# A change to a kernel

A Trainium2 kernel in raw Bass. Each change is traced through the code before it is run; then its result is given, and at the end why.

## The inputs

From the reference program:

~~~python
kernel_name = 'mk_adj_preln_d2_adj_r2_4ad4a1'
~~~

The reference program's inputs, by name, type and shape:

~~~text
x: float32 [16, 512, 384]
adj: float32 [16, 512, 512]
L0_gnn_Wl: float32 [2, 384, 384]
L0_gnn_bl: float32 [2, 384]
L0_gnn_Ws: float32 [2, 384, 384]
L0_gnn_bs: float32 [2, 384]
L0_gnn_Wr: float32 [2, 384, 384]
L0_gnn_br: float32 [2, 384]
L0_gnn_ln_w: float32 [2, 384]
L0_gnn_ln_b: float32 [2, 384]
L1_gnn_W_left: float32 [2, 384, 384]
L1_gnn_W_right: float32 [2, 384, 384]
L1_gnn_W_lin: float32 [2, 384, 384]
L1_gnn_b_lin: float32 [2, 384]
L1_gnn_ln_a: float32 [2, 384]
L1_gnn_ln_b: float32 [2, 384]
~~~

## The kernel

This version passes the check below. Parts that the changes do not touch are left out, as marked.

~~~python
from contextlib import ExitStack
import concourse.bass as bass
from concourse import mybir
ALU = mybir.AluOpType
ACT = mybir.ActivationFunctionType
AX_X = mybir.AxisListType.X
F32 = mybir.dt.float32
F32R = mybir.dt.float32r
P = 128
LAYERS = 4
NORM_EPS, ATT_EPS, SOFT_EPS, EXP_EPS = 1e-5, 1e-10, 1e-12, 1e-3
MIN_COLS = 256
def sections(last):
    out = []
    for l in range(LAYERS):
        ahead = l == LAYERS - 1
        out += [("E", 0, l)] + [("N", 1, 1), ("Z", 1, 1)] * (l == 2) + [("F", 0, l)] + [("X", 1, 0)] * (l == 0)
        out += [("H", 0, l)] + [("Z", 1, 0)] * (l == 0) + [("D", 0, l), ("T", 1, l), ("K", 0, l)] + [("R", 0, l)] * (l % 2)
        out += [("E", 1, l)] + [("X", 0, 0), ("Z", 0, 0)] * (ahead and not last)
        out += [("F", 1, l)] + [("N", 0, 1)] * (l == 1) + [("H", 1, l)] + [("Z", 0, 1)] * (l == 1) + [("D", 1, l)]
        out += [("T", 0, (l + 1) % LAYERS)] * (not (ahead and last)) + [("K", 1, l)] + [("R", 1, l)] * (l % 2)
    return out
AHEAD = [("X", 0, 0), ("Z", 0, 0), ("T", 0, 0)]
SOFT, EXPL, BOTH = (0, 1), (2, 3), (0, 1, 2, 3)
class Signal:
    def __init__(self, ctx, nc, name, keys, step=1, ahead=0):
        self.sem = ctx.enter_context(nc.semaphore(name))
        self.index = {k: n for n, k in enumerate(keys)}
        assert len(self.index) == len(keys)
        self.turn, self.step, self.ahead = len(keys), step, ahead
    def credit(self, eng):
        if self.turn > self.ahead:
            eng.sem_inc(self.sem, (self.turn - self.ahead) * self.step)
    def at(self, it, key, back=0):
        return (it + 1) * (self.turn * self.step) + (self.index[key] + 1 - back) * self.step
def program(nc, x, adj, adj_t, wl, bl, ws, bs, wr, br, ln_w, ln_b, w_left, w_right, w_lin, b_lin, ln_a, ln_b2, norm_t, out):
    G, S, D = x.shape
    NT, NC, PAIRS = S // P, D // P, G // 2
    DX = D + 2
    SCALE = float(D) ** -0.5
    LOOP, LAST = sections(False), sections(True)
    DIAG = NT
    def keys(section, layers, n, loop=LOOP):
        return [(b, l, i) for s, b, l in loop if s == section and l in layers for i in range(n)]
    def jobs_of(s, b, l):
        soft = l in SOFT
        if s == "T":
            return [("T", b, l, c) for c in range(NC)]
        if s == "E" and soft:
            return [("U", b, l, t) for t in range(NT)]
        if s == "E":
            return [("M", b, l, i) for i in range(2 * NC)]
        if s == "F" and soft:
            return [("V", b, l, i) for i in range(2 * NT)]
# ... lines 55 to 65 left out
    jobs = [j for s in LOOP for j in jobs_of(*s)]
    bank_of = {j: n % 8 for n, j in enumerate(jobs)}
    def occupants(order):
        held, before = {}, {}
        for turn in (0, 1):
            for j in [j for s in (LOOP if turn == 0 else order) for j in jobs_of(*s)]:
                before[j] = held.get(bank_of[j])
                held[bank_of[j]] = (j, turn)
        return {j: (k[0], 1 - k[1]) for j, k in before.items() if k}
    V_KEYS = [(b, l, i) for k, b, l, i in jobs if k == "V"]
    with ExitStack() as ctx:
        def sb(name, shape, dt=F32):
            return ctx.enter_context(nc.sbuf_tensor(name, shape, dt))
        def signal(name, k, step=1, ahead=0):
            return Signal(ctx, nc, name, k, step, ahead)
        bank = [ctx.enter_context(nc.psum_tensor(f"bank{i}", [P, 512], F32)) for i in range(8)]
        xs = [sb(f"x{b}", [P, NT, D]) for b in range(2)]
        adjs = [sb(f"adj{b}", [P, NT, S]) for b in range(2)]
        adjt = [sb(f"adjT{b}", [P, NT, S]) for b in range(2)]
        hthi = [sb(f"hThi{b}", [P, NC, S], F32R) for b in range(2)]
        htlo = [sb(f"hTlo{b}", [P, NC, S], F32R) for b in range(2)]
        HRING = 2
# ... lines 88 to 101 left out
        RING = 2
# ... lines 103 to 109 left out
        ident = sb("ident", [P, P])
        m_up = sb("m_up", [P, P])
        m_lo = sb("m_lo", [P, P])
        half = sb("half", [P, 2, NT])
        stats = sb("stats", [P, NT, 6])
        carrier = sb("carrier", [P, 1])
        diag_scratch = sb("diag_scratch", [P, P])
        mv = sb("mv", [P, 2, LAYERS, NT, 2])
        vecs = {k: sb(k, [P, 2, LAYERS, NT]) for k in
                ("rmax", "nmax", "esum", "dsum", "diag", "den", "rec", "rec2", "va", "vb", "root", "rs", "off")}
        xmv = sb("xmv", [P, 2, 2, NT, 2])
        xvec = {k: sb("x" + k, [P, 2, 2, NT]) for k in ("va", "root", "off")}
        x_in = [signal(f"x_in{b}", ["x"], 16, 1) for b in range(2)]
        adj_in = [signal(f"adj_in{b}", ["a"], 16, 1) for b in range(2)]
        adjt_in = [signal(f"adjT_in{b}", ["a"], 16, 1) for b in range(2)]
        w_in = [signal(f"w_in{s}", [1, 2, 3, 0], 16, 1) for s in range(3)]
        bias_in = [signal(f"bias_in{s}", [1, 2, 3, 0] if s == 2 else [1, 0], 16, 1) for s in range(3)]
        gb_in = signal("gb_in", [1, 3], 32)
        gbt_in = ctx.enter_context(nc.semaphore("gbT_in"))
        stored = [signal(f"stored{b}", ["o"], 32) for b in range(2)]
        full = {k: signal("full_" + k, [(b, l, i) for kk, b, l, i in jobs if kk == k], 1, NC * (k == "T"))
                for k in ("T", "U", "M", "V", "HS", "D", "C", "UL", "UR")}
        masks_done = ctx.enter_context(nc.semaphore("masks_done"))
        mask_step = ctx.enter_context(nc.semaphore("mask_step"))
        const_done = ctx.enter_context(nc.semaphore("const_done"))
# ... lines 135 to 178 left out
        affine_done = signal("affine_done", keys("R", BOTH, NT))
        resid_done = signal("resid_done", keys("R", BOTH, NT))
        x_keys = [(b, 0 if s == "X" else 1, t) for s, b, l in LOOP if s in "XN" for t in range(NT)]
        x_one = [(b, 0 if s == "X" else 1) for s, b, l in LOOP if s in "XN"]
        z_one = [(b, ph) for s, b, ph in LOOP if s == "Z"]
        xstats_done = signal("xstats_done", x_keys, 1, NT)
        xaggr_done = signal("xaggr_done", x_keys, 1, NT)
        xva_done = signal("xva_done", x_one, 1, 1)
        xroot_done = signal("xroot_done", x_one, 1, 1)
        xoff_done = signal("xoff_done", z_one, 1, 1)
        xnorm_done = signal("xnorm_done", [(b, ph, t) for b, ph in z_one for t in range(NT)], 1, NT)
        whi_done = [signal(f"whi_done{s}", [1, 2, 3, 0], 1, 1) for s in range(3)]
        wlo_done = [signal(f"wlo_done{s}", [1, 2, 3, 0], 1, 1) for s in range(3)]
        empties = {"T": relu_done, "U": exp_done, "M": mlo_done, "V": biased_done, "HS": hs_done,
                   "D": dlo_done, "UL": left_done, "UR": right_done}
        def w_turn(it, l):
            return it - (l == 0)
        def h_turn(it, b, l):
            return it - ((b, l) == (0, 0))
        def turns(eng, run, own, split_w=None):
            for s in own:
                s.credit(eng)
            for s in AHEAD:
                run(*s, -1, None)
            if split_w:
                for s in range(3):
                    split_w(s, 0, -1)
            with eng.Fori(0, PAIRS - 1) as it:
                for s in LOOP:
                    run(*s, it, False)
            for s in LAST:
                run(*s, PAIRS - 1, True)
        block = ctx.enter_context(nc.Block())
        @block.sync
        def _(sp):
            w_dram = lambda s, l: ((wl, wr, ws) if l < 2 else (w_left, w_right, w_lin))[s][l % 2].rearrange("(c p) o -> p c o", p=P)
            b_dram = lambda s, l: ((bl, br, bs) if l < 2 else (None, None, b_lin))[s][l % 2:l % 2 + 1, :].partition_broadcast(P)
            def load_w(s, l, it):
                sp.dma_start(wraw[:, s], w_dram(s, l)).then_inc(w_in[s].sem, 16)
            def load_bias(s, l):
                sp.dma_start(bias[:, s, :], b_dram(s, l)).then_inc(bias_in[s].sem, 16)
            def load_x(b, pair):
                sp.dma_start(xs[b][:, :, :], x[pair * 2 + b].rearrange("(t p) d -> p t d", p=P)).then_inc(x_in[b].sem, 16)
            def load_adj(b, pair):
                sp.dma_start(adjs[b][:, :, :], adj[pair * 2 + b].rearrange("(t p) s -> p t s", p=P)).then_inc(adj_in[b].sem, 16)
            def load_adjt(b, pair):
                sp.dma_start(adjt[b][:, :, :], adj_t[pair * 2 + b].rearrange("(t p) s -> p t s", p=P)).then_inc(adjt_in[b].sem, 16)
            for s in (*w_in, *bias_in, gb_in, *stored):
                s.credit(sp)
            load_x(0, 0)
            sp.dma_start(gbt[:, :, :, :], norm_t).then_inc(gbt_in, 16)
            load_adj(0, 0)
            for s in range(3):
                load_w(s, 0, -1)
                load_bias(s, 0)
            load_x(1, 0)
            load_adj(1, 0)
            load_adjt(0, 0)
            load_adjt(1, 0)
            def run(s, b, l, it, last):
                nxt = (l + 1) % LAYERS
                if s == "E" and b == 0 and l in (0, 2):
                    prev = it - (l == 0)
                    sp.wait_ge(affine_done.sem, affine_done.at(prev, (1, 3 if l == 0 else 1, NT - 1)))
                    g_, b_ = (ln_w, ln_b) if l == 0 else (ln_a, ln_b2)
                    sp.dma_start(gb[:, 0, :], g_[1:2, :].partition_broadcast(P)).then_inc(gb_in.sem, 16)
                    sp.dma_start(gb[:, 1, :], b_[1:2, :].partition_broadcast(P)).then_inc(gb_in.sem, 16)
                if s == "F" and b == 0:
                    for w in range(3):
                        sp.wait_ge(whi_done[w].sem, whi_done[w].at(w_turn(it, l), l))
                        sp.wait_ge(wlo_done[w].sem, wlo_done[w].at(w_turn(it, l), l))
                        load_w(w, nxt, it)
                if s == "H" and b == 1:
                    if l in SOFT:
                        sp.wait_ge(hs_done.sem, hs_done.at(it, (1, l, NT - 1)))
                    else:
                        sp.wait_ge(biased_done.sem, biased_done.at(it, (1, l, NT - 1)))
                    for w in range(3):
                        if w == 2 or nxt in SOFT:
                            load_bias(w, nxt)
                if s == "R" and l == LAYERS - 1:
                    rows = out[it * 2 + b].rearrange("(t p) d -> p t d", p=P)
                    for h in range(2):
                        half_ = slice(h * NT // 2, (h + 1) * NT // 2)
                        sp.wait_ge(resid_done.sem, resid_done.at(it, (b, l, half_.stop - 1)))
                        sp.dma_start(rows[:, half_, :], n[:, half_, :]).then_inc(stored[b].sem, 16)
                    if not last:
                        load_x(b, it + 1)
                        load_adj(b, it + 1)
                        load_adjt(b, it + 1)
            with sp.Fori(0, PAIRS - 1) as it:
                for s in LOOP:
                    run(*s, it, False)
            for s in LAST:
                run(*s, PAIRS - 1, True)
            for b in range(2):
                sp.wait_ge(stored[b].sem, stored[b].at(PAIRS - 1, "o"))
        @block.tensor
        def _(pe):
            before = {False: occupants(LOOP), True: occupants(LAST)}
            def open_bank(job, it, last):
                if last is not None:
                    (k, b, l, i), turn = before[last][job]
                    s = empties[k] if k != "C" else ctx_done if l in SOFT else ectx_done
                    if not (k == "M" and job[0] in ("UL", "UR")):
                        pe.wait_ge(s.sem, s.at(it - turn, (b, l, i)))
                return bank[bank_of[job]]
            def split_product(dst, terms, ready=None):
                total = 3 * len(terms)
                k = 0
                for n, (shi, slo, rhi, rlo) in enumerate(terms):
                    if ready:
                        ready(n)
                    for a, c in ((shi, rhi), (shi, rlo), (slo, rhi)):
                        ins = pe.matmul(dst, a, c, start=(k == 0), stop=(k == total - 1))
                        k += 1
                return ins
            def wait_h(b, l, it):
                pe.wait_ge(hthi_done.sem, hthi_done.at(h_turn(it, b, l), (b, l, NC - 1)))
                pe.wait_ge(htlo_done.sem, htlo_done.at(h_turn(it, b, l), (b, l, NC - 1)))
            def wait_w(s, l, it):
                pe.wait_ge(whi_done[s].sem, whi_done[s].at(w_turn(it, l), l))
                pe.wait_ge(wlo_done[s].sem, wlo_done[s].at(w_turn(it, l), l))
            def rows_times_w(job, b, t, s, it, last):
                dst = open_bank(job, it, last)
                cols = slice(t * P, (t + 1) * P)
                split_product(dst[:, 0:D], [(hthi[b][:, c, cols], htlo[b][:, c, cols], whi[:, s, c, :], wlo[:, s, c, :])
                                            for c in range(NC)]).then_inc(full[job[0]].sem, 1)
            def run(s, b, l, it, last):
                soft = l in SOFT
                for job in jobs_of(s, b, l):
                    kind, _, _, i = job
                    if kind == "T":
                        if l in (0, 2):
                            pe.wait_ge(xnorm_done.sem, xnorm_done.at(it, (b, l // 2, NT - 1)))
                        else:
                            pe.wait_ge(norm_done.sem, norm_done.at(it, (b, l - 1, NT - 1)))
                        dst = open_bank(job, it, last)
                        for t in range(NT):
                            ins = pe.transpose(dst[:, t * P:(t + 1) * P], n[:, t, i * P:(i + 1) * P], ident[:, :])
                        ins.then_inc(full["T"].sem, 1)
                    if kind == "U":
                        if i == 0:
                            wait_h(b, l, it)
                        cols = slice(i * P, (i + 1) * P)
                        dst = open_bank(job, it, last)
                        split_product(dst[:, :], [(hthi[b][:, c, cols], htlo[b][:, c, cols], hthi[b][:, c, :], htlo[b][:, c, :])
# ... lines 326 to 366 left out
                        ins.then_inc(full["D"].sem, 1)
                    if kind == "C" and soft:
# ... lines 369 to 371 left out
                        def parts_ready(k):
                            a = pairs[k][0]
                            pe.wait_ge(dhi_done.sem, dhi_done.at(it, (b, l, a)))
                            pe.wait_ge(dlo_done.sem, dlo_done.at(it, (b, l, a)))
                            if k == 0:
                                pe.wait_ge(vhi_done.sem, vhi_done.at(it, (b, l, 2 * NT - 1)))
                                pe.wait_ge(vlo_done.sem, vlo_done.at(it, (b, l, 2 * NT - 1)))
                        split_product(dst[:, 0:D], [(athi[:, a, cols], atlo[:, a, cols], vhi[:, v, :], vlo[:, v, :])
                                                    for a, v in pairs], parts_ready if i == 0 else None).then_inc(full["C"].sem, 1)
                    if kind == "C" and not soft:
                        cols = slice(i * P, (i + 1) * P)
                        dst = open_bank(job, it, last)
                        def rows_ready(j):
                            pe.wait_ge(ahi_done.sem, ahi_done.at(it, (b, l, j)))
                            pe.wait_ge(alo_done.sem, alo_done.at(it, (b, l, j)))
                            pe.wait_ge(vhi_done.sem, vhi_done.at(it, (b, l, j)))
                            pe.wait_ge(vlo_done.sem, vlo_done.at(it, (b, l, j)))
                        split_product(dst[:, 0:DX], [(athi[:, j, cols], atlo[:, j, cols], linhi[:, j, :], linlo[:, j, :])
                                                     for j in range(NT)], rows_ready if i == 0 else None).then_inc(full["C"].sem, 1)
            pe.wait_ge(masks_done, 3)
            pe.wait_ge(const_done, 3)
            turns(pe, run, full.values())
        def source_of(kind, b, l, i):
            return bank[bank_of[(kind, b, l, i)]]
        @block.scalar
        def _(act):
            def split_w(s, l, it):
                act.wait_ge(w_in[s].sem, w_in[s].at(it, l))
                act.activation(whi[:, s], wraw[:, s], ACT.Copy).then_inc(whi_done[s].sem, 1)
            def value_hi(b, l, i, it):
                dst = vhi[:, i, :] if l in SOFT else linhi[:, i, 0:D]
                act.wait_ge(biased_done.sem, biased_done.at(it, (b, l, i)))
                act.activation(dst, biased[:, biased_done.index[(b, l, i)] % RING, :], ACT.Copy).then_inc(vhi_done.sem, 1)
            def att_hi(b, l, t, it):
                act.wait_ge(weighted_done.sem, weighted_done.at(it, (b, l, t)))
                act.activation(athi[:, t, :], e[:, t, :], ACT.Copy).then_inc(ahi_done.sem, 1)
            def run(s, b, l, it, last):
                soft = l in SOFT
                if s == "Z":
                    ph = l
                    act.wait_ge(xoff_done.sem, xoff_done.at(it, (b, ph)))
                    if ph == 0:
                        if last is not None and b == 1:
                            act.wait_ge(relu_done.sem, relu_done.at(it - 1, (0, 0, NC - 1)))
                        if last is not None:
                            act.wait_ge(stored[b].sem, stored[b].at(it - b, "o"))
                    for t in range(NT):
                        act.activation(n[:, t, :], xs[b][:, t, :], ACT.Identity, bias=xvec["off"][:, b, ph, t:t + 1],
                                       scale=xvec["root"][:, b, ph, t:t + 1]).then_inc(xnorm_done.sem, 1)
                if s == "T":
                    for c in range(NC):
# ... lines 423 to 443 left out
                if s == "F" and soft:
                    for i in range(2 * NT):
                        value_hi(b, l, i, it)
                if s == "F" and not soft:
                    value_hi(b, l, 0, it)
                    for t in range(NT):
                        act.wait_ge(scores_done.sem, scores_done.at(it, (b, l, t)))
                        act.activation(e[:, t, :], e[:, t, :], ACT.Exp, scale=SCALE).then_inc(exp_done.sem, 1)
                        if t > 0:
                            att_hi(b, l, t - 1, it)
                if s == "H" and not soft:
                    value_hi(b, l, 1, it)
                    att_hi(b, l, NT - 1, it)
# ... lines 457 to 460 left out
                        act.wait_ge(full["D"].sem, full["D"].at(it, (b, l, i)))
                        act.activation(athi[:, i, :], source_of("D", b, l, i)[:, :], ACT.Copy).then_inc(dhi_done.sem, 1)
                if s == "K":
                    if b == 1:
                        k, i = ("HS", NT - 1) if soft else ("V", NT - 1)
                        act.wait_ge(full[k].sem, full[k].at(it, (b, l, i)))
                        for w in range(3):
                            split_w(w, (l + 1) % LAYERS, it)
                    if last and (b, l) == (1, 3):
                        act.wait_ge(stored[0].sem, stored[0].at(it, "o"))
                    if not soft:
                        for t in range(NT):
                            act.wait_ge(rrec_done.sem, rrec_done.at(it, (b, l, t)))
# ... lines 474 to 479 left out
            act.wait_ge(gbt_in, 16)
            turns(act, run, [relu_done, exp_done, vhi_done, dhi_done, mhi_done, ahi_done, ectx_done, norm_done, xnorm_done, *whi_done], split_w)
        @block.vector
        def _(dve):
            def add_bias(b, l, i, it):
                slot = i // NT if l in SOFT else 2
                dve.wait_ge(full["V"].sem, full["V"].at(it, (b, l, i)))
                if i % NT == 0:
                    dve.wait_ge(bias_in[slot].sem, bias_in[slot].at(w_turn(it, l), l))
                dve.wait_ge(vhi_done.sem, vhi_done.at(it, (b, l, i), RING))
                dve.wait_ge(vlo_done.sem, vlo_done.at(it, (b, l, i), RING))
                dve.tensor_tensor(biased[:, biased_done.index[(b, l, i)] % RING, :], source_of("V", b, l, i)[:, 0:D],
                                  bias[:, slot, :], ALU.add).then_inc(biased_done.sem, 1)
            def att_lo(b, l, t, it):
                dve.wait_ge(ahi_done.sem, ahi_done.at(it, (b, l, t)))
                dve.tensor_tensor(atlo[:, t, :], e[:, t, :], athi[:, t, :].bitcast(F32), ALU.subtract).then_inc(alo_done.sem, 1)
            def weigh(b, l, t, it):
                dve.wait_ge(exp_done.sem, exp_done.at(it, (b, l, t)))
                dve.tensor_tensor(e[:, t, :], e[:, t, :], adjt[b][:, t, :], ALU.mult).then_inc(weighted_done.sem, 1)
            def norm_x(b, ph, it):
                for t in range(NT):
                    dve.bn_stats(stats[:, t, :], xs[b][:, t, :]).then_inc(xstats_done.sem, 1)
                dve.wait_ge(xstats_done.sem, xstats_done.at(it, (b, ph, NT - 1)))
                dve.tensor_copy(carrier[:, :], stats[:, NT - 1, 0:1])
                for t in range(NT):
                    dve.bn_aggr(xmv[:, b, ph, t, :], stats[:, t, :]).then_inc(xaggr_done.sem, 1)
                dve.wait_ge(xaggr_done.sem, xaggr_done.at(it, (b, ph, NT - 1)))
                dve.tensor_scalar(xvec["va"][:, b, ph, :], xmv[:, b, ph, :, 1], NORM_EPS, None, ALU.add).then_inc(xva_done.sem, 1)
            def offset_x(b, ph, it):
                dve.wait_ge(xroot_done.sem, xroot_done.at(it, (b, ph)))
                dve.scalar_tensor_tensor(out=xvec["off"][:, b, ph, :], in0=xmv[:, b, ph, :, 0], scalar=-1.0,
                                         in1=xvec["root"][:, b, ph, :], op0=ALU.mult, op1=ALU.mult).then_inc(xoff_done.sem, 1)
            def run(s, b, l, it, last):
                soft = l in SOFT
                v = {k: t[:, b, l, :] for k, t in vecs.items()}
                if s == "X":
                    dve.wait_ge(x_in[b].sem, x_in[b].at(it - b, "x"))
                    norm_x(b, 0, it)
                if s == "T":
                    for c in range(NC):
                        dve.wait_ge(relu_done.sem, relu_done.at(it, (b, l, c)))
                        dve.tensor_copy(hthi[b][:, c, :], htf[:, relu_done.index[(b, l, c)] % HRING, :]).then_inc(hthi_done.sem, 1)
                if s == "E" and soft:
                    for t in range(NT):
                        dve.wait_ge(full["U"].sem, full["U"].at(it, (b, l, t)))
                        dve.tensor_reduce(v["rmax"][:, t:t + 1], source_of("U", b, l, t)[:, :], AX_X, ALU.max).then_inc(max_done.sem, 1)
                        dve.wait_ge(max_done.sem, max_done.at(it, (b, l, t)))
                        dve.tensor_scalar(v["nmax"][:, t:t + 1], v["rmax"][:, t:t + 1], -SCALE, None, ALU.mult).then_inc(nmax_done.sem, 1)
                if s == "E" and not soft:
                    for i in range(2 * NC):
                        dve.wait_ge(mhi_done.sem, mhi_done.at(it, (b, l, i)))
                        dve.tensor_tensor(mlo[:, i, :], source_of("M", b, l, i)[:, :], mhi[:, i, :].bitcast(F32),
                                          ALU.subtract).then_inc(mlo_done.sem, 1)
                if s == "F" and soft:
                    if l == 0:
                        dve.wait_ge(adj_in[b].sem, adj_in[b].at(it - 1, "a"))
                    for i in range(2 * NT):
                        add_bias(b, l, i, it)
                        if i < NT:
                            dve.wait_ge(exp_done.sem, exp_done.at(it, (b, l, i)))
                            dve.tensor_tensor_reduce(e[:, i, :], e[:, i, :], adjs[b][:, i, :], 1.0, 0.0, ALU.mult, ALU.add,
                                                     v["dsum"][:, i:i + 1]).then_inc(masked_done.sem, 1)
                        else:
                            t = i - NT
                            dve.wait_ge(masked_done.sem, masked_done.at(it, (b, l, t)))
# ... lines 545 to 553 left out
                    dve.tensor_tensor(v["rec2"], v["rec"], v["rec"], ALU.mult).then_inc(rec2_done.sem, 1)
                if s == "F" and not soft:
                    add_bias(b, l, 0, it)
                    if l == 2:
# ... lines 558 to 563 left out
                            dve.wait_ge(ahi_done.sem, ahi_done.at(it, (b, l, 0), 1))
                        if t > 0:
                            dve.tensor_tensor(e[:, t, 0:lo], source_of("UL", b, l, t)[:, 0:lo], adjt[b][:, t, 0:lo], ALU.mult)
                        dve.tensor_tensor(lower[:, t, :], source_of("UL", b, l, t)[:, lo:lo + P], upper[:, t, :],
                                          ALU.mult).then_inc(left_done.sem, 1)
                        dve.wait_ge(full["UR"].sem, full["UR"].at(it, (b, l, t)))
                        dve.tensor_tensor(e[:, t, lo:S], source_of("UR", b, l, t)[:, lo:S], adjs[b][:, t, lo:S],
                                          ALU.mult).then_inc(right_done.sem, 1)
                        if t >= 1:
                            weigh(b, l, t - 1, it)
                        if t >= 2:
                            att_lo(b, l, t - 2, it)
                if s == "H" and soft:
                    dve.wait_ge(bias_in[2].sem, bias_in[2].at(w_turn(it, l), l))
                    for t in range(NT):
                        dve.wait_ge(full["HS"].sem, full["HS"].at(it, (b, l, t)))
                        dve.tensor_tensor(hs[:, t, :], source_of("HS", b, l, t)[:, 0:D], bias[:, 2, :], ALU.add).then_inc(hs_done.sem, 1)
                if s == "H" and not soft:
                    add_bias(b, l, 1, it)
                    weigh(b, l, NT - 1, it)
                    att_lo(b, l, NT - 2, it)
                    add_bias(b, l, 2, it)
                    att_lo(b, l, NT - 1, it)
                    add_bias(b, l, 3, it)
                if s == "D" and soft:
                    for i in range(NT + 1):
                        dve.wait_ge(dhi_done.sem, dhi_done.at(it, (b, l, i)))
                        dve.tensor_tensor(atlo[:, i, :], source_of("D", b, l, i)[:, :], athi[:, i, :].bitcast(F32),
                                          ALU.subtract).then_inc(dlo_done.sem, 1)
                if s == "K":
# ... lines 594 to 596 left out
                    for t in range(NT):
                        dve.wait_ge(full["C"].sem, full["C"].at(it, (b, l, t)))
                        if soft:
                            dve.scalar_tensor_tensor(out=n[:, t, :], in0=hs[:, t, :], scalar=v["diag"][:, t:t + 1],
                                                     in1=source_of("C", b, l, t)[:, 0:D], op0=ALU.mult, op1=ALU.add).then_inc(ctx_done.sem, 1)
                            dve.wait_ge(ctx_done.sem, ctx_done.at(it, (b, l, t)))
                        else:
                            dve.tensor_scalar(v["den"][:, t:t + 1], source_of("C", b, l, t)[:, D:D + 1], ATT_EPS, None,
                                              ALU.add).then_inc(rsum_done.sem, 1)
                            dve.wait_ge(rsum_done.sem, rsum_done.at(it, (b, l, t)))
                            dve.reciprocal(v["rec"][:, t:t + 1], v["den"][:, t:t + 1]).then_inc(rrec_done.sem, 1)
                            dve.wait_ge(ectx_done.sem, ectx_done.at(it, (b, l, t)))
                        dve.bn_stats(stats[:, t, :], n[:, t, :]).then_inc(stats_done.sem, 1)
                    dve.wait_ge(stats_done.sem, stats_done.at(it, (b, l, NT - 1)))
                    dve.tensor_copy(carrier[:, :], stats[:, NT - 1, 0:1])
                    for t in range(NT):
                        dve.bn_aggr(mv[:, b, l, t, :], stats[:, t, :]).then_inc(aggr_done.sem, 1)
                    dve.wait_ge(aggr_done.sem, aggr_done.at(it, (b, l, NT - 1)))
                    mean, var = mv[:, b, l, :, 0], mv[:, b, l, :, 1]
                    if soft:
                        dve.tensor_tensor(v["va"], var, v["rec2"], ALU.mult).then_inc(va_done.sem, 1)
                        dve.wait_ge(va_done.sem, va_done.at(it, (b, l, 0)))
                        dve.tensor_scalar(v["vb"], v["va"], SOFT_EPS, None, ALU.add).then_inc(vb_done.sem, 1)
                        dve.wait_ge(root_done.sem, root_done.at(it, (b, l, 0)))
                        dve.tensor_tensor(v["rs"], v["root"], v["rec"], ALU.mult).then_inc(rs_done.sem, 1)
                    else:
                        dve.tensor_scalar(v["va"], var, float(D) / (D - 1), None, ALU.mult).then_inc(va_done.sem, 1)
                        dve.wait_ge(root_done.sem, root_done.at(it, (b, l, 0)))
                        dve.tensor_scalar(v["vb"], v["root"], EXP_EPS, None, ALU.add).then_inc(eps_done.sem, 1)
                        dve.wait_ge(eps_done.sem, eps_done.at(it, (b, l, 0)))
                        dve.reciprocal(v["rs"], v["vb"]).then_inc(rs_done.sem, 1)
# ... lines 628 to 630 left out
                if s == "R":
# ... lines 632 to 635 left out
                    for t in range(NT):
                        dve.wait_ge(affine_done.sem, affine_done.at(it, (b, l, t)))
                        dst = xs[b] if l == 1 else n
                        dve.scalar_tensor_tensor(out=dst[:, t, :], in0=n[:, t, :], scalar=0.0, in1=xs[b][:, t, :],
                                                 op0=ALU.max, op1=ALU.add).then_inc(resid_done.sem, 1)
                if s == "N":
                    dve.wait_ge(resid_done.sem, resid_done.at(it, (b, 1, NT - 1)))
                    norm_x(b, 1, it)
                if s == "Z":
                    offset_x(b, l, it)
            dve.memset(half[:, 0, :], 0.5).then_inc(const_done, 1)
            dve.memset(half[:, 1, :], -0.5).then_inc(const_done, 1)
            dve.memset(linhi[:, :, D:DX].bitcast(F32), 1.0).then_inc(const_done, 1)
            dve.memset(linlo[:, :, D:DX].bitcast(F32), 0.0).then_inc(const_done, 1)
            dve.wait_ge(masks_done, 3)
            turns(dve, run, [hthi_done, max_done, nmax_done, masked_done, diag_done, lower_done, den_done, rec_done, rec2_done, biased_done,
                             hs_done, dlo_done, mlo_done, right_done, left_done, weighted_done, gain_done, alo_done, rsum_done, rrec_done, ctx_done,
                             stats_done, aggr_done, va_done, vb_done, eps_done, rs_done, off_done, resid_done,
                             xstats_done, xaggr_done, xva_done, xoff_done])
        @block.gpsimd
        def _(pool):
            def split_w(s, l, it):
                pool.wait_ge(whi_done[s].sem, whi_done[s].at(it, l))
                pool.tensor_tensor(wlo[:, s], wraw[:, s], whi[:, s].bitcast(F32), ALU.subtract).then_inc(wlo_done[s].sem, 1)
            def value_lo(b, l, i, it):
                hi, dst = (vhi[:, i, :], vlo[:, i, :]) if l in SOFT else (linhi[:, i, 0:D], linlo[:, i, 0:D])
                pool.wait_ge(vhi_done.sem, vhi_done.at(it, (b, l, i)))
                pool.tensor_tensor(dst, biased[:, biased_done.index[(b, l, i)] % RING, :], hi.bitcast(F32),
                                   ALU.subtract).then_inc(vlo_done.sem, 1)
            def diagonal(a):
                v = a[:, :, :].rearrange("p t s -> p (t s)")
                return [v[:, t * (S + P):t * (S + P) + P] for t in range(NT)]
            def run(s, b, l, it, last):
                soft = l in SOFT
                if s == "T":
                    for c in range(NC):
                        pool.wait_ge(hthi_done.sem, hthi_done.at(it, (b, l, c)))
                        pool.tensor_tensor(htlo[b][:, c, :], htf[:, relu_done.index[(b, l, c)] % HRING, :], hthi[b][:, c, :].bitcast(F32),
                                           ALU.subtract).then_inc(htlo_done.sem, 1)
                if s == "F" and soft:
                    for i in range(2 * NT):
                        value_lo(b, l, i, it)
                        if i >= NT:
                            t = i - NT
                            pool.wait_ge(masked_done.sem, masked_done.at(it, (b, l, t)))
                            pool.tensor_tensor(upper[:, t, :], diagonal(e)[t], m_up[:, :], ALU.mult).then_inc(upper_done.sem, 1)
                if s == "E" and not soft:
                    if l == 2:
                        pool.wait_ge(masked_done.sem, masked_done.at(it, (b, 1, NT - 1)))
                        for blk in diagonal(adjs[b]):
                            ins = pool.tensor_tensor(blk, blk, m_up[:, :], ALU.mult)
                        ins.then_inc(adjr_done.sem, 1)
                        pool.wait_ge(adjt_in[b].sem, adjt_in[b].at(it - 1, "a"))
                    pool.wait_ge(left_done.sem, left_done.at(it, (b, l, 0), 1))
                    if l == 2 and b == 0:
                        pool.wait_ge(full["D"].sem, full["D"].at(it, (1, 1, NT)))
                    for t, blk in enumerate(diagonal(adjt[b])):
                        ins = pool.tensor_tensor(upper[:, t, :], blk, m_up[:, :], ALU.mult)
                    ins.then_inc(adjl_done.sem, 1)
                    pool.wait_ge(adjl_done.sem, adjl_done.at(it, (b, l, 0)))
                    for t, blk in enumerate(diagonal(adjt[b])):
                        ins = pool.tensor_tensor(upper[:, t, :], blk, upper[:, t, :], ALU.subtract)
                    ins.then_inc(adjl2_done.sem, 1)
                if s == "F" and not soft:
                    value_lo(b, l, 0, it)
                    for t in range(NT):
                        blk = diagonal(e)[t]
                        pool.wait_ge(right_done.sem, right_done.at(it, (b, l, t)))
                        pool.tensor_tensor(blk, blk, lower[:, t, :], ALU.add).then_inc(scores_done.sem, 1)
                if s == "H" and not soft:
                    for t in range(1, NT):
                        value_lo(b, l, t, it)
                if s == "K":
                    if b == 1:
                        split_w(0, (l + 1) % LAYERS, it)
                        split_w(1, (l + 1) % LAYERS, it)
                    src = vb_done if soft else va_done
                    pool.wait_ge(src.sem, src.at(it, (b, l, 0)))
                    pool.tensor_tensor(vecs["root"][:, b, l, :], vecs["vb" if soft else "va"][:, b, l, :],
                                       half[:, 1 if soft else 0, :], ALU.pow).then_inc(root_done.sem, 1)
                    if b == 1:
                        split_w(2, (l + 1) % LAYERS, it)
                if s == "R":
                    pool.wait_ge(gb_in.sem, gb_in.at(it, l))
                    for t in range(NT):
                        pool.wait_ge(gain_done.sem, gain_done.at(it, (b, l, t)))
                        pool.tensor_tensor(n[:, t, :], n[:, t, :], gb[:, 1, :], ALU.add).then_inc(affine_done.sem, 1)
                if s in "XN":
                    ph = 0 if s == "X" else 1
                    pool.wait_ge(xva_done.sem, xva_done.at(it, (b, ph)))
                    pool.tensor_tensor(xvec["root"][:, b, ph, :], xvec["va"][:, b, ph, :], half[:, 1, :],
                                       ALU.pow).then_inc(xroot_done.sem, 1)
            for m in (ident, m_up, m_lo):
                pool.memset(m[:, :], 1.0).then_inc(mask_step, 1)
            pool.wait_ge(mask_step, 3)
            for m, op, sign in ((ident, ALU.is_equal, 1), (m_up, ALU.is_gt, 1), (m_lo, ALU.is_gt, -1)):
                pool.affine_select(out=m[:, :], in_=m[:, :], compare_op=op, fill=0.0, base=0,
                                   pattern=[[sign, P]], channel_multiplier=-sign).then_inc(masks_done, 1)
            pool.wait_ge(masks_done, 3)
            pool.wait_ge(const_done, 4)
            turns(pool, run, [htlo_done, upper_done, vlo_done, adjr_done, adjl_done, adjl2_done, scores_done,
                              root_done, affine_done, xroot_done, *wlo_done], split_w)
_NAMES = ["L0_gnn_Wl", "L0_gnn_bl", "L0_gnn_Ws", "L0_gnn_bs", "L0_gnn_Wr", "L0_gnn_br", "L0_gnn_ln_w", "L0_gnn_ln_b",
          "L1_gnn_W_left", "L1_gnn_W_right", "L1_gnn_W_lin", "L1_gnn_b_lin", "L1_gnn_ln_a", "L1_gnn_ln_b"]
def kernel(**inputs):
# ... lines 741 to 746 left out
    def give(name, a):
        a = _np.ascontiguousarray(a)
        arrays[f"in_{name}_dram"] = a
        args.append(nc.dram_tensor(f"in_{name}_dram", a.shape, _mybir.dt.from_np(a.dtype), kind="ExternalInput").ap())
# ... lines 751 to 755 left out
    for name in _NAMES:
        a = _np.asarray(inputs[name])
        give(name, a.transpose(0, 2, 1) if a.ndim == 3 else a)
    norms = _np.stack([_np.asarray(inputs[k])[0] for k in ("L0_gnn_ln_w", "L0_gnn_ln_b", "L1_gnn_ln_a", "L1_gnn_ln_b")])
    give("norm_t", norms.reshape(2, 2, -1, P).transpose(3, 0, 1, 2))
    out = nc.dram_tensor("out_0_dram", x.shape, _mybir.dt.float32, kind="ExternalOutput").ap()
# ... lines 762 to 765 left out
~~~

## The check

Each version is built for the chip and then run in the instruction-level simulator with its race detector on. The run must end, and the outputs must be finite and agree with the reference within bounds. A version can fail by a data race, a semaphore race, a deadlock, NaN or inf, wrong values, a read of memory that it has not written, or a refusal by the build. The simulator fills memory that was never written with NaN and refuses most reads of bytes that still belong to an earlier tile.

## Change 1, to the kernel above

~~~diff
--- before.py
+++ after.py
@@ -16,8 +16,7 @@
         ahead = l == LAYERS - 1
         out += [("E", 0, l)] + [("N", 1, 1), ("Z", 1, 1)] * (l == 2) + [("F", 0, l)] + [("X", 1, 0)] * (l == 0)
         out += [("H", 0, l)] + [("Z", 1, 0)] * (l == 0) + [("D", 0, l), ("T", 1, l), ("K", 0, l)] + [("R", 0, l)] * (l % 2)
-        out += [("E", 1, l)] + [("X", 0, 0), ("Z", 0, 0)] * (ahead and not last)
-        out += [("F", 1, l)] + [("N", 0, 1)] * (l == 1) + [("H", 1, l)] + [("Z", 0, 1)] * (l == 1) + [("D", 1, l)]
+        out += [("E", 1, l), ("F", 1, l)] + [("X", 0, 0), ("Z", 0, 0)] * (ahead and not last) + [("N", 0, 1)] * (l == 1) + [("H", 1, l)] + [("Z", 0, 1)] * (l == 1) + [("D", 1, l)]
         out += [("T", 0, (l + 1) % LAYERS)] * (not (ahead and last)) + [("K", 1, l)] + [("R", 1, l)] * (l % 2)
     return out
 AHEAD = [("X", 0, 0), ("Z", 0, 0), ("T", 0, 0)]
@@ -39,6 +38,7 @@
     DX = D + 2
     SCALE = float(D) ** -0.5
     LOOP, LAST = sections(False), sections(True)
+    HALVES = [slice(0, NT // 2), slice(NT // 2, NT)]
     DIAG = NT
     def keys(section, layers, n, loop=LOOP):
         return [(b, l, i) for s, b, l in loop if s == section and l in layers for i in range(n)]
@@ -119,7 +119,7 @@
                 ("rmax", "nmax", "esum", "dsum", "diag", "den", "rec", "rec2", "va", "vb", "root", "rs", "off")}
         xmv = sb("xmv", [P, 2, 2, NT, 2])
         xvec = {k: sb("x" + k, [P, 2, 2, NT]) for k in ("va", "root", "off")}
-        x_in = [signal(f"x_in{b}", ["x"], 16, 1) for b in range(2)]
+        x_in = [[signal(f"x_in{b}_{h}", ["x"], 16, 1) for h in range(2)] for b in range(2)]
         adj_in = [signal(f"adj_in{b}", ["a"], 16, 1) for b in range(2)]
         adjt_in = [signal(f"adjT_in{b}", ["a"], 16, 1) for b in range(2)]
         w_in = [signal(f"w_in{s}", [1, 2, 3, 0], 16, 1) for s in range(3)]
@@ -217,21 +217,24 @@
                 sp.dma_start(wraw[:, s], w_dram(s, l)).then_inc(w_in[s].sem, 16)
             def load_bias(s, l):
                 sp.dma_start(bias[:, s, :], b_dram(s, l)).then_inc(bias_in[s].sem, 16)
-            def load_x(b, pair):
-                sp.dma_start(xs[b][:, :, :], x[pair * 2 + b].rearrange("(t p) d -> p t d", p=P)).then_inc(x_in[b].sem, 16)
+            def load_x(b, pair, h):
+                rows = x[pair * 2 + b].rearrange("(t p) d -> p t d", p=P)
+                sp.dma_start(xs[b][:, HALVES[h], :], rows[:, HALVES[h], :]).then_inc(x_in[b][h].sem, 16)
             def load_adj(b, pair):
                 sp.dma_start(adjs[b][:, :, :], adj[pair * 2 + b].rearrange("(t p) s -> p t s", p=P)).then_inc(adj_in[b].sem, 16)
             def load_adjt(b, pair):
                 sp.dma_start(adjt[b][:, :, :], adj_t[pair * 2 + b].rearrange("(t p) s -> p t s", p=P)).then_inc(adjt_in[b].sem, 16)
             for s in (*w_in, *bias_in, gb_in, *stored):
                 s.credit(sp)
-            load_x(0, 0)
+            for h in range(2):
+                load_x(0, 0, h)
             sp.dma_start(gbt[:, :, :, :], norm_t).then_inc(gbt_in, 16)
             load_adj(0, 0)
             for s in range(3):
                 load_w(s, 0, -1)
                 load_bias(s, 0)
-            load_x(1, 0)
+            for h in range(2):
+                load_x(1, 0, h)
             load_adj(1, 0)
             load_adjt(0, 0)
             load_adjt(1, 0)
@@ -258,12 +261,12 @@
                             load_bias(w, nxt)
                 if s == "R" and l == LAYERS - 1:
                     rows = out[it * 2 + b].rearrange("(t p) d -> p t d", p=P)
-                    for h in range(2):
-                        half_ = slice(h * NT // 2, (h + 1) * NT // 2)
-                        sp.wait_ge(resid_done.sem, resid_done.at(it, (b, l, half_.stop - 1)))
-                        sp.dma_start(rows[:, half_, :], n[:, half_, :]).then_inc(stored[b].sem, 16)
+                    for h, tiles in enumerate(HALVES):
+                        sp.wait_ge(resid_done.sem, resid_done.at(it, (b, l, tiles.stop - 1)))
+                        sp.dma_start(rows[:, tiles, :], n[:, tiles, :]).then_inc(stored[b].sem, 16)
+                        if not last:
+                            load_x(b, it + 1, h)
                     if not last:
-                        load_x(b, it + 1)
                         load_adj(b, it + 1)
                         load_adjt(b, it + 1)
             with sp.Fori(0, PAIRS - 1) as it:
@@ -498,7 +501,13 @@
                 dve.tensor_tensor(e[:, t, :], e[:, t, :], adjt[b][:, t, :], ALU.mult).then_inc(weighted_done.sem, 1)
             def norm_x(b, ph, it):
                 for t in range(NT):
-                    dve.bn_stats(stats[:, t, :], xs[b][:, t, :]).then_inc(xstats_done.sem, 1)
+                    stats_x(b, t)
+                aggregate_x(b, ph, it)
+            def stats_x(b, t):
+                dve.bn_stats(stats[:, t, :], xs[b][:, t, :]).then_inc(xstats_done.sem, 1)
+            def x_loaded(b, it, h):
+                dve.wait_ge(x_in[b][h].sem, x_in[b][h].at(it - b, "x"))
+            def aggregate_x(b, ph, it):
                 dve.wait_ge(xstats_done.sem, xstats_done.at(it, (b, ph, NT - 1)))
                 dve.tensor_copy(carrier[:, :], stats[:, NT - 1, 0:1])
                 for t in range(NT):
@@ -512,9 +521,12 @@
             def run(s, b, l, it, last):
                 soft = l in SOFT
                 v = {k: t[:, b, l, :] for k, t in vecs.items()}
-                if s == "X":
-                    dve.wait_ge(x_in[b].sem, x_in[b].at(it - b, "x"))
-                    norm_x(b, 0, it)
+                if s == "X" and not (b == 0 and last is not None):
+                    for t in range(NT):
+                        if t % (NT // 2) == 0:
+                            x_loaded(b, it, t // (NT // 2))
+                        stats_x(b, t)
+                    aggregate_x(b, 0, it)
                 if s == "T":
                     for c in range(NC):
                         dve.wait_ge(relu_done.sem, relu_done.at(it, (b, l, c)))
@@ -573,6 +585,12 @@
                             weigh(b, l, t - 1, it)
                         if t >= 2:
                             att_lo(b, l, t - 2, it)
+                        if (b, l) == (1, LAYERS - 1) and not last and t in (1, 2):
+                            x_loaded(0, it, t - 1)
+                            for tile in range(NT)[HALVES[t - 1]]:
+                                stats_x(0, tile)
+                            if t == 2:
+                                aggregate_x(0, 0, it)
                 if s == "H" and soft:
                     dve.wait_ge(bias_in[2].sem, bias_in[2].at(w_turn(it, l), l))
                     for t in range(NT):
@@ -662,6 +680,10 @@
                 pool.wait_ge(vhi_done.sem, vhi_done.at(it, (b, l, i)))
                 pool.tensor_tensor(dst, biased[:, biased_done.index[(b, l, i)] % RING, :], hi.bitcast(F32),
                                    ALU.subtract).then_inc(vlo_done.sem, 1)
+            def root_x(b, ph, it):
+                pool.wait_ge(xva_done.sem, xva_done.at(it, (b, ph)))
+                pool.tensor_tensor(xvec["root"][:, b, ph, :], xvec["va"][:, b, ph, :], half[:, 1, :],
+                                   ALU.pow).then_inc(xroot_done.sem, 1)
             def diagonal(a):
                 v = a[:, :, :].rearrange("p t s -> p (t s)")
                 return [v[:, t * (S + P):t * (S + P) + P] for t in range(NT)]
@@ -697,11 +719,14 @@
                         ins = pool.tensor_tensor(upper[:, t, :], blk, upper[:, t, :], ALU.subtract)
                     ins.then_inc(adjl2_done.sem, 1)
                 if s == "F" and not soft:
-                    value_lo(b, l, 0, it)
-                    for t in range(NT):
+                    for t in range(NT):
+                        if (b, l, t) == (1, LAYERS - 1, NT - 1) and not last:
+                            root_x(0, 0, it)
                         blk = diagonal(e)[t]
                         pool.wait_ge(right_done.sem, right_done.at(it, (b, l, t)))
                         pool.tensor_tensor(blk, blk, lower[:, t, :], ALU.add).then_inc(scores_done.sem, 1)
+                        if t == 0:
+                            value_lo(b, l, 0, it)
                 if s == "H" and not soft:
                     for t in range(1, NT):
                         value_lo(b, l, t, it)
@@ -713,18 +738,17 @@
                     pool.wait_ge(src.sem, src.at(it, (b, l, 0)))
                     pool.tensor_tensor(vecs["root"][:, b, l, :], vecs["vb" if soft else "va"][:, b, l, :],
                                        half[:, 1 if soft else 0, :], ALU.pow).then_inc(root_done.sem, 1)
-                    if b == 1:
+                    if b == 1 and l % 2 == 0:
                         split_w(2, (l + 1) % LAYERS, it)
                 if s == "R":
                     pool.wait_ge(gb_in.sem, gb_in.at(it, l))
                     for t in range(NT):
                         pool.wait_ge(gain_done.sem, gain_done.at(it, (b, l, t)))
                         pool.tensor_tensor(n[:, t, :], n[:, t, :], gb[:, 1, :], ALU.add).then_inc(affine_done.sem, 1)
-                if s in "XN":
-                    ph = 0 if s == "X" else 1
-                    pool.wait_ge(xva_done.sem, xva_done.at(it, (b, ph)))
-                    pool.tensor_tensor(xvec["root"][:, b, ph, :], xvec["va"][:, b, ph, :], half[:, 1, :],
-                                       ALU.pow).then_inc(xroot_done.sem, 1)
+                    if b == 1:
+                        split_w(2, (l + 1) % LAYERS, it)
+                if s in "XN" and not (s == "X" and b == 0 and last is not None):
+                    root_x(b, 0 if s == "X" else 1, it)
             for m in (ident, m_up, m_lo):
                 pool.memset(m[:, :], 1.0).then_inc(mask_step, 1)
             pool.wait_ge(mask_step, 3)
~~~

### Trace

1. The hunks in order.
- sections: X(0,0) and Z(0,0) of layer 3 move from before F(1,3) to after it.
- HALVES: two slices of range(NT), used by the sync and vector blocks.
- x_in: one semaphore per (b, h) instead of one per b.
- load_x: takes h and moves half of xs[b]; the prologue issues both halves.
- R on sync: each half of x for the next pair is loaded right after the store of that half.
- norm_x: split into stats_x and aggregate_x; x_loaded is added.
- X on vector: half-wise waits, skipped for b == 0 inside the loop.
- F(1,3) on vector: stats for x[0] inserted at t = 1 and 2, touching stats, carrier, xmv, va.
- gpsimd: root_x inserted in F(1,3) before t = NT-1, value_lo(0) moved after the first scores add, split_w(2) moved to R for odd layers, X(0,0) skipped in the loop.

2. Shapes. U fills `dst[:, :]` of a 512-column bank and T places NT blocks of P in a bank, consistent with NT = 4. HALVES is then 0:2 and 2:4, and `range(NT)[HALVES[t - 1]]` gives tiles 0,1 at t = 1 and 2,3 at t = 2. The waits on resid_done use indices 1 and 3, as before.

3. x_in counts. There is one key, step 16, ahead 1, so there is no credit. `at(it, "x")` is (it+1)*16 + 16. The AHEAD run for b = 0 has it = -1: wait 16, met by the prologue load of that half. In F(1,3) at it = 0, `x_loaded(0, it, h)` waits 32, met by the load issued in R(0,3) of it = 0. At it = PAIRS-2 it waits PAIRS*16, the PAIRS-th load. For b = 1, X(1,0) at it = 0 uses at(-1) = 16, the prologue; at it = 1 it uses 32, from R(1,3) of it = 0. Each semaphore has one DMA in flight, since the next load on it follows a resid_done that the vector queue produces after the wait. The Trainium skill's DMA page warns about two in-flight DMAs sharing one semaphore; separate semaphores per half avoid that.

4. Does the early load of half 0 overwrite x still in use? It is issued after resid_done(b,3,1). Resid tiles 0 and 1 are the last reads of xs[b][:, 0:2], and the increment sits on those reads. Resid tiles 2 and 3 touch xs[b][:, 2:4] only. Scalar's phase-1 reads of xs[b] precede, through xnorm_done, T and the layers after it. The store reads n, not xs. The adjacency loads still follow resid index 3.

5. Section keys. x_keys in loop order is (1,0), (0,1), (1,1), (0,0), both before and after, because (0,0) remains last. z_one keeps its order too. AHEAD increments once for (0,0) under ahead = NT or 1. In the loop, vector and gpsimd skip X(0,0) but emit the same increments in F(1,3): 4 xstats, 4 xaggr, 1 xva, 1 xroot. With last = True both F insertions are skipped, and LAST has no X(0,0). With last = None the X section runs in full. No increment is doubled or missing.

6. Are stats safe when shared? K(0,3) has waited aggr_done before its end, so its reads are complete before the first x bn_stats. aggregate_x waits xstats_done at tile 3 before bn_aggr, and xaggr_done before va. The next bn_stats is in K(1,3), after that wait. xmv and va are last read for (0,0) one iteration earlier, upstream through xoff, xnorm and T.

7. Can F(1,3) lock up? Vector at t = 1: weigh(0) needs exp 0, which needs scores 0, which needs right 0. It then waits for x half 0; sync in R(0,3) waits only on resid, older on the vector queue. At t = 2: weigh(1) needs exp 1 from scores 1; att_lo(0) needs ahi 0, which scalar issues after exp 1 once weighted 0 exists. Then half 1 and xva. Gpsimd handles t = 0, 1, 2 first, then root_x waits xva, already reachable, and then right 3. Vector at t = 3 needs exp 2 from scores 2 and ahi 1, neither behind root_x. Vector's Z waits xroot, produced before gpsimd's last add. Scalar's F finishes with scores 3 and weighted 2; Z then waits xoff and stored[0]. No cycle is in the printed lines; the lines left out at the start of the vector loop in F are not printed.

8. Z(0,0) writes n later now. n was last read by the store of R(0,3), and Z still waits stored[0] at it. F(1,3) uses e, lower, upper, biased and linhi, not n. T(0,0) waits xnorm_done, and K(1,3) writes n only after T, whose ordering is unchanged. Scalar's reads of xs[0] follow both half loads through vector's two waits, va, root and off.

9. value_lo(0) after scores 0: it waits vhi_done(0), which scalar issues before any exp. Could right_done(0) need vlo 0? Vector's add_bias(0) waits vlo two keys back, which is the previous user; the add_bias that reuses this ring slot is index 2, in H, and waits vlo 0. The increments stay 0, 1, 2, 3. The tensor engine reads linlo only in C, after vlo waits. Overwriting linlo is ordered after the earlier C through full V of this pass, since matmuls complete in program order.

10. split_w(2). Sections R exist for l = 1 and 3, K for all. Even layers split in K(1,l), odd ones in R(1,l): once each, for targets 1, 2, 3, 0. Readers of wlo_done[2]: sync in F(0,l+1), and the tensor engine's wait_w calls, whose sites are left out; any use for the next layer lies after K(1,l) in its queue. R(1,l) needs gain_done, norm and gb_in. For l = 1, gb was issued at E(0,0), before sync waits on the new wlo; for l = 3, at E(0,2). At E(0,0) of the next pair sync waits affine_done(1,3,3), incremented before the moved split. No cycle. wraw[:, 2] stays until that wlo arrives, as sync waits for it before reloading. Overwriting wlo[:, 2] follows whi_done[2], which scalar raises after the last HS or V product of b = 1.

11. root_x operands are unchanged SBUF tensors with the same pow on gpsimd, and xvec["root"] for (0,0) was last read by the previous Z. Two semaphores are added; no tensor grows. Partial loads keep 128 partitions and contiguous rows of D.

12. Weighing: no fault was found in counts, ordering or operands. The riskiest new access is the early reload of xs[b][:, 0:2] while resid still works on tiles 2 and 3, closed by the resid_done wait at `tiles.stop - 1` and the disjoint slices. Next is the vector wait for x inside F(1,3), closed by sync needing only older resid increments. The forecast is a pass, with some residual risk in omitted lines.

Verdict before the run: it passes the check (chance of passing: 90 in 100).

### Result

The version passed the check.

## Why change 1 passed

A near version failed with a semaphore race:

~~~text
SemaphoreRace: DVE (I-6473) waits for semaphore $100 x_in0 >= 16, which can be met by SP (I-61) (incremented it to 16) and also by SP (I-62) (incremented it to 32): on hardware the wait may pass after either.
~~~

From that version to this one (the hunks that bear on the fault; one other is left out):

~~~diff
--- before.py
+++ after.py
@@ -120,5 +120,5 @@
         xmv = sb("xmv", [P, 2, 2, NT, 2])
         xvec = {k: sb("x" + k, [P, 2, 2, NT]) for k in ("va", "root", "off")}
-        x_in = [signal(f"x_in{b}", [0, 1], 16, 2) for b in range(2)]
+        x_in = [[signal(f"x_in{b}_{h}", ["x"], 16, 1) for h in range(2)] for b in range(2)]
         adj_in = [signal(f"adj_in{b}", ["a"], 16, 1) for b in range(2)]
         adjt_in = [signal(f"adjT_in{b}", ["a"], 16, 1) for b in range(2)]
@@ -218,7 +218,7 @@
             def load_bias(s, l):
                 sp.dma_start(bias[:, s, :], b_dram(s, l)).then_inc(bias_in[s].sem, 16)
-            def load_x(b, pair, tiles):
+            def load_x(b, pair, h):
                 rows = x[pair * 2 + b].rearrange("(t p) d -> p t d", p=P)
-                sp.dma_start(xs[b][:, tiles, :], rows[:, tiles, :]).then_inc(x_in[b].sem, 16)
+                sp.dma_start(xs[b][:, HALVES[h], :], rows[:, HALVES[h], :]).then_inc(x_in[b][h].sem, 16)
             def load_adj(b, pair):
                 sp.dma_start(adjs[b][:, :, :], adj[pair * 2 + b].rearrange("(t p) s -> p t s", p=P)).then_inc(adj_in[b].sem, 16)
@@ -227,6 +227,6 @@
             for s in (*w_in, *bias_in, gb_in, *stored):
                 s.credit(sp)
-            for tiles in HALVES:
-                load_x(0, 0, tiles)
+            for h in range(2):
+                load_x(0, 0, h)
             sp.dma_start(gbt[:, :, :, :], norm_t).then_inc(gbt_in, 16)
             load_adj(0, 0)
@@ -262,9 +262,9 @@
                 if s == "R" and l == LAYERS - 1:
                     rows = out[it * 2 + b].rearrange("(t p) d -> p t d", p=P)
-                    for tiles in HALVES:
+                    for h, tiles in enumerate(HALVES):
                         sp.wait_ge(resid_done.sem, resid_done.at(it, (b, l, tiles.stop - 1)))
                         sp.dma_start(rows[:, tiles, :], n[:, tiles, :]).then_inc(stored[b].sem, 16)
                         if not last:
-                            load_x(b, it + 1, tiles)
+                            load_x(b, it + 1, h)
                     if not last:
                         load_adj(b, it + 1)
@@ -507,5 +507,5 @@
                 dve.bn_stats(stats[:, t, :], xs[b][:, t, :]).then_inc(xstats_done.sem, 1)
             def x_loaded(b, it, h):
-                dve.wait_ge(x_in[b].sem, x_in[b].at(it - b, h))
+                dve.wait_ge(x_in[b][h].sem, x_in[b][h].at(it - b, "x"))
             def aggregate_x(b, ph, it):
                 dve.wait_ge(xstats_done.sem, xstats_done.at(it, (b, ph, NT - 1)))
~~~

The easiest place to break was the wait for only half of `xs[b]`. Both halves are issued back to back by `for h in range(2): load_x(0, 0, h)`, so two DMAs are in flight while vector wants only the first. The near version used `signal(f"x_in{b}", [0, 1], 16, 2)` and waited `x_in[b].at(it - b, h)`. For b = 0, it = -1, h = 0 that is 0 + 16 = 16. The message shows SP (I-61) bringing x_in0 to 16 and SP (I-62) to 32, either of which can meet DVE (I-6473). The rule is in the message. The Trainium skill's DMA page gives the chip's reason: engine completions of a later DMA can fill an earlier one's count, so each in-flight slot needs its own semaphore.

The passing version has `x_in[b][h]` with one key and step 16. At it = -1 each half waits 16, and at it = 0 in F(1,3) each waits 32. The next `load_x(b, it + 1, h)` is issued only after `resid_done` for that half, which vector produces after its x wait, so no semaphore has two loads outstanding. The same `resid_done` wait, at `tiles.stop - 1`, keeps the reload of one half off bytes still being read. `stored[b]` also takes two DMAs, but its readers wait for the full 32 per turn.

The trace in hindsight. Step 3 decided it: it computed 16, 32 and PAIRS*16 for the half-wise waits, showed that each semaphore has one load in flight, and named the shared-semaphore hazard that the near version met. Step 4 closed the early reload of the half. The passing run settles for the checker the lock-up question of step 7 and the moved `split_w(2)` of step 10. Step 7 rested partly on lines left out at the start of the vector loop, step 10 on unprinted `wait_w` call sites, step 2 inferred NT = 4, and step 9 took linlo's readers from the printed tensor code. The chip: not run.

To carry over. When one load is split into parts that are waited for separately, check that each part in flight has its own semaphore, and that the next load on that semaphore is issued only after the previous wait on it has passed or the loads which that wait counts are known to have landed.
